# A change to a kernel

A Trainium2 kernel in raw Bass. Each change is traced through the code before it is run; then its result is given, and at the end why.

## The inputs

From the reference program:

~~~python
kernel_name = 'mk_gnn_preln_d1_gnn_r32_e89b06'
~~~

The reference program's inputs, by name, type and shape:

~~~text
x: float32 [3125, 128]
src: int32 [103125]
dst: int32 [103125]
edge_attr_64: float32 [103125, 64]
L0_gnn_Wf1: float32 [320, 128]
L0_gnn_bf1: float32 [128]
L0_gnn_Ws1: float32 [320, 128]
L0_gnn_bs1: float32 [128]
L0_gnn_gamma1: float32 [128]
L0_gnn_beta1: float32 [128]
L0_gnn_rmean1: float32 [128]
L0_gnn_rvar1: float32 [128]
L0_gnn_Wf2: float32 [320, 128]
L0_gnn_bf2: float32 [128]
L0_gnn_Ws2: float32 [320, 128]
L0_gnn_bs2: float32 [128]
L0_gnn_gamma2: float32 [128]
L0_gnn_beta2: float32 [128]
L0_gnn_rmean2: float32 [128]
L0_gnn_rvar2: float32 [128]
~~~

## The kernel

This version passes the check below. Parts that the changes do not touch are left out, as marked.

~~~python
from contextlib import ExitStack
import concourse.bass as bass
from concourse import mybir
F32 = mybir.dt.float32
I32 = mybir.dt.int32
ALU = mybir.AluOpType
ACT = mybir.ActivationFunctionType
AX_X = mybir.AxisListType.X
P = 128
WINDOW = 64
GROUP = 8
QUAD = 4
QUADS = GROUP // QUAD
UNIT = 5
BANK = 512
EPS = 1e-5
LAYERS = 2
def edge_groups(edges):
    return -(-edges // (P * GROUP))
def padded_nodes(nodes):
    return -(-(nodes + WINDOW + 1) // (P * UNIT)) * P * UNIT
def cgconv_kernel(nc, nodes, edges, x_rows, x_cols, src_cols, dst_cols, dst_row, edge_feats, w_src, w_dst,
                  w_edge, bias, params, out):
    F = x_rows.shape[1]
    FE = edge_feats.shape[0]
    C = 2 * F
    NODES = x_rows.shape[0]
    BLOCKS = NODES // P
    UNITS = BLOCKS // UNIT
    UCOLS = UNIT * P
    GROUPS = dst_cols.shape[1] // GROUP
    TILES = GROUPS * GROUP
    QN = GROUPS * QUADS
    GE = GROUP * P
    QC = QUAD * C
    CHUNKS = [(c, min(BANK, NODES - c)) for c in range(0, NODES, BANK)]
    NCH = len(CHUNKS)
    assert F == P and FE + WINDOW == P and GROUPS > 3
    source_table = [nc.dram_tensor(f"source_table{l}", (NODES, C), F32).ap() for l in range(LAYERS)]
    target_table = [nc.dram_tensor(f"target_table{l}", (NODES, C), F32).ap() for l in range(LAYERS)]
    with ExitStack() as ctx:
        def sb(name, shape, dt=F32):
            return ctx.enter_context(nc.sbuf_tensor(name, shape, dt))
        def sem(name):
            return ctx.enter_context(nc.semaphore(name))
        rows = sb("rows", [P, BLOCKS, F])
        xT = sb("xT", [P, NODES])
        hT = sb("hT", [P, NODES])
        sums = sb("sums", [P, NODES])
        counts = sb("counts", [P, NODES])
        inverse = sb("inverse", [P, NODES])
        update = sb("update", [P, 2, UCOLS])
        stats = sb("stats", [P, BLOCKS, 6])
        moments = sb("moments", [P, BLOCKS, 2])
        deviation = sb("deviation", [P, BLOCKS])
        rstd = sb("rstd", [P, BLOCKS])
        wsrc = sb("wsrc", [P, LAYERS, C])
        wdst = sb("wdst", [P, LAYERS, C])
# ... lines 59 to 65 left out
        ident = sb("ident", [P, P])
        ones = sb("ones", [P, P])
# ... lines 68 to 70 left out
        dst_i = sb("dst_i", [P, TILES], I32)
# ... lines 72 to 81 left out
        src_i = sb("src_i", [P, 2, GROUP], I32)
        gathered = sb("gathered", [P, 4, QC])
        z = sb("z", [P, 4, QC])
        soft = sb("soft", [P, 4, QC])
        message = sb("message", [P, 4, QUAD * F])
        onehot = sb("onehot", [P, 2, GROUP * WINDOW])
        clipped = sb("clipped", [P, 2, WINDOW])
        slot_i = sb("slot_i", [P, 2], I32)
        all_onehot = rows[:, :, :].rearrange("p b f -> p (b f)")
        ps = ctx.enter_context(nc.psum_tensor("ps", [P, 8 * BANK], F32))
        Z_AT = [0, QC]
        SUM_AT = [4 * BANK, 5 * BANK]
        CNT_AT = [6 * BANK, 7 * BANK]
        UNIT_AT = [0, 3 * BANK]
        x_landed = [sem(f"x_landed{u}") for u in range(UNITS)]
        xT_landed = sem("xT_landed")
        targets_landed = sem("targets_landed")
        source_weights_landed = sem("source_weights_landed")
        weights_landed = sem("weights_landed")
        params_landed = sem("params_landed")
        filled = sem("filled")
        constants_ready = sem("constants_ready")
# ... lines 104 to 130 left out
        z_added = sem("z_added")
        act_step = sem("act_step")
        logs_ready = sem("logs_ready")
        soft_ready = sem("soft_ready")
        gates_ready = sem("gates_ready")
        messages_ready = sem("messages_ready")
        onehot_ready = sem("onehot_ready")
        quads_summed = sem("quads_summed")
        sums_added = sem("sums_added")
        counted = sem("counted")
        inverted = sem("inverted")
        g_loaded = sem("g_loaded")
        g_open = sem("g_open")
        g_rows = sem("g_rows")
        g_z = sem("g_z")
        g_dve = sem("g_dve")
        g_act = sem("g_act")
        g_chunk = sem("g_chunk")
        g_added = sem("g_added")
        inverse_step = sem("inverse_step")
        update_half = sem("update_half")
        nodes_updated = sem("nodes_updated")
# ... lines 153 to 155 left out
        PLAN = [("t", 0, 0)]
# ... lines 157 to 161 left out
        def takes(eng_kind, item):
            return sum((k == "d") == (eng_kind == "dve") for k, *_ in PLAN[:PLAN.index(item) + 1])
        USES = [-(-GROUPS // 2), GROUPS // 2]
        def landings(layer, q, i):
            return i + (layer * USES[q] + 1)
        LAST_GROUP = GROUPS - 1
        SPARE = TILES - -(-edges // P)
        LAST_SLOT = 2 * (LAST_GROUP % 2) + 1
        assert SPARE < QUAD and (GROUPS < 4 or GROUPS % 2)
        def rows_value(layer, q, h, i):
            value = landings(layer, q, i) * 16 * QUAD
            if 2 * q + h == LAST_SLOT:
                last = isinstance(i, int) and 2 * i + q == LAST_GROUP
                value = value - 16 * SPARE * (layer + last)
            return value
        def table_unit(table, u):
            return table[u * UCOLS:(u + 1) * UCOLS, :].rearrange("(k p) c -> p k c", p=P)
        def wait_taken(eng, item):
            kind = "dve" if item[0] == "d" else "act"
            eng.wait_ge(dve_took if kind == "dve" else act_took, takes(kind, item))
        def stage_total(layer, s):
            return 16 * (layer + 1) * len(range(s, UNITS, 2))
        def stage(table, u):
            ring = gathered if table == 0 else z
            flat = ring[:, :, :].rearrange("p s c -> p (s c)")
            at = (u % 2) * UNIT * C
            return flat[:, at:at + UNIT * C].rearrange("p (k c) -> p k c", c=C)
        def stage_wait(eng, layer, table, u):
            before = layer * len(range(u % 2, UNITS, 2)) + u // 2
            if before:
                eng.wait_ge(stage_stored[table][u % 2], 16 * before)
        def run_groups(eng, step, ahead):
            peel = 2 + ahead // 2 * 2
            last = peel + (GROUPS - 1 - peel) // 2 * 2
            for g in range(peel):
                step(g, g % 2, g // 2)
            with eng.Fori(peel // 2, last // 2) as i:
                step(2 * i, 0, i)
                step(2 * i + 1, 1, i)
            for g in range(last, GROUPS + ahead):
                step(g, g % 2, g // 2)
        def is_sorted(eng):
            eng.wait_ge(flag_ready, 1)
            return eng.value_load(sorted_flag[0:1, 0:1], min_val=0, max_val=1)
        @block.sync
        def _(sp):
            for u in range(UNITS):
                sp.dma_start(rows[:, u * UNIT:(u + 1) * UNIT, :],
                             x_rows[u * UCOLS:(u + 1) * UCOLS, :].rearrange("(k p) f -> p k f", p=P))\
                    .then_inc(x_landed[u], 16)
            sp.dma_start(dst_i[:, :], dst_cols).then_inc(targets_landed, 16)
            sp.dma_start(wdst[:, :, :], w_dst.rearrange("l p c -> p l c")).then_inc(weights_landed, 16)
            for s in range(2):
                sp.dma_start(right[WINDOW:P, :, s, :], w_edge.rearrange("l p c -> p l c"))\
                    .then_inc(weights_landed, 16)
            sp.dma_start(biasb[:, :, :], bias.rearrange("l c -> (l c)").rearrange("(a l c) -> a l c", a=1, l=LAYERS)
                         .broadcast_to([P, LAYERS, C])).then_inc(weights_landed, 16)
            def store_table(layer, table, dram):
                for u in range(UNITS):
                    wait_taken(sp, ("sd"[table], layer, u))
                    sp.dma_start(table_unit(dram, u), stage(table, u)).then_inc(stage_stored[table][u % 2], 16)
            def load_edges(layer, g, q, i):
                if isinstance(g, int) and g < 2:
                    if layer:
                        sp.wait_ge(z_ready, layer * QN)
                        for s in range(4):
                            sp.wait_ge(rows_landed[s], rows_value(layer - 1, s // 2, s % 2, USES[s // 2] - 1))
# ... lines 229 to 241 left out
            def load_window(layer, g, q):
                first = sp.value_load(dst_i[0:1, bass.ds(g * GROUP, 1)], min_val=0, max_val=nodes - 1)
                sp.dma_start(right[0:WINDOW, layer, q, :], target_table[layer][bass.ds(first, WINDOW), :])\
                    .then_inc(window_landed[q], 16)
            def group_loads(layer):
                def step(g, q, i):
                    if not (isinstance(g, int) and g < 2):
                        load_edges(layer, g, q, i)
                    load_window(layer, g, q)
                return step
            def target_stored(layer):
                store_table(layer, 1, target_table[layer])
                for s in range(2):
                    sp.wait_ge(stage_stored[1][s], stage_total(layer, s))
            def general_loads(layer):
                with sp.Fori(0, TILES) as t:
                    T = t + layer * TILES
                    sp.wait_ge(g_added, T * NCH + 1)
                    sp.sem_inc(loads_open, 1)
                    sp.dma_start(slot_i[:, 0:1], src_cols[:, bass.ds(t, 1)],
                                 allow_slow_non_contiguous=True).then_inc(g_loaded, 16)
                    sp.dma_start(slot_i[:, 1:2], dst_cols[:, bass.ds(t, 1)],
                                 allow_slow_non_contiguous=True).then_inc(g_loaded, 16)
                    sp.dma_start(left[WINDOW:P, 0, 0:P], edge_feats[:, bass.ds(t * P, P)])\
                        .then_inc(g_loaded, 16)
# ... lines 267 to 294 left out
        def _(pool):
            nc.gpsimd.memset(eps[:, :], EPS).then_inc(constants_ready, 1)
            nc.gpsimd.memset(ones[:, :], 1.0).then_inc(constants_ready, 1)
            nc.gpsimd.memset(ident[:, :], 0.0).then_inc(filled, 1)
            pool.wait_ge(filled, 1)
            nc.gpsimd.affine_select(out=ident[:, :], in_=ident[:, :], compare_op=ALU.not_equal, fill=1.0,
                                    base=0, pattern=[[-1, P]], channel_multiplier=1)\
                .then_inc(constants_ready, 1)
            nc.gpsimd.iota(part_id[:, :], [[0, 1]], base=0, channel_multiplier=1,
                           allow_small_or_imprecise_dtypes=True).then_inc(constants_ready, 1)
            nc.gpsimd.iota(node_ids[:, :], [[1, NODES]], base=0, channel_multiplier=0,
                           allow_small_or_imprecise_dtypes=True).then_inc(constants_ready, 1)
            nc.gpsimd.memset(counts[:, :], 0.0).then_inc(constants_ready, 1)
            nc.gpsimd.memset(inverse[:, :], 1.0).then_inc(constants_ready, 1)
            nc.gpsimd.memset(sums[:, :], 0.0).then_inc(g_added, 1)
            def gathers(layer):
                def step(g, q, i):
                    pool.wait_ge(src_landed[q], 16 * landings(layer, q, i))
                    for h in range(QUADS):
                        n = g * QUADS + h + layer * QN
                        slot = 2 * q + h
                        if not (isinstance(n, int) and n < 4):
                            pool.wait_ge(z_added, n - 3)
                        pool.sem_inc(gather_open, 1)
                        last = isinstance(g, int) and g == LAST_GROUP and h == QUADS - 1
                        for k in range(QUAD - SPARE * last):
                            t = h * QUAD + k
                            pool.indirect_dma_start(
                                out=gathered[:, slot, k * C:(k + 1) * C], out_offset=None,
                                in_=source_table[layer],
                                in_offset=bass.IndirectOffsetOnAxis(ap=src_i[:, q, t:t + 1], axis=0))\
                                .then_inc(rows_landed[slot], 16)
                return step
            def general_gathers(layer):
                with pool.Fori(0, TILES) as t:
                    T = t + layer * TILES
                    pool.wait_ge(g_loaded, (T + 1) * 48)
                    pool.sem_inc(g_open, 1)
                    for k, table in enumerate((source_table, target_table)):
                        pool.indirect_dma_start(
                            out=gathered[:, 0, k * C:(k + 1) * C], out_offset=None, in_=table[layer],
                            in_offset=bass.IndirectOffsetOnAxis(ap=slot_i[:, k:k + 1], axis=0))\
                            .then_inc(g_rows, 16)
            flag = None
            for layer in range(LAYERS):
                if layer:
                    pool.wait_ge(update_half, layer * UNITS)
                    nc.gpsimd.memset(sums[:, :], 0.0).then_inc(cleared, 1)
                for s in range(2):
                    pool.wait_ge(stage_stored[0][s], stage_total(layer, s))
                if flag is None:
                    flag = is_sorted(pool)
                with pool.If(flag == 1):
                    run_groups(pool, gathers(layer), 0)
                with pool.Else():
                    general_gathers(layer)
        @block.scalar
        def _(act):
            act.dma_start(par[:, :, :], params).then_inc(params_landed, 16)
            act.dma_start(wsrc[:, :, :], w_src.rearrange("l p c -> p l c")).then_inc(source_weights_landed, 16)
            act.wait_ge(params_landed, 16)
            act.wait_ge(constants_ready, 1)
            nc.scalar.activation(spread[:, :], par[:, :, 3], ACT.Sqrt, bias=eps[:, 0:1]).then_inc(spread_done, 1)
            def take_rows(u):
                act.wait_ge(unit_made, PLAN.index(("t", 0, u)) + 1)
                at = UNIT_AT[PLAN.index(("t", 0, u)) % 2]
                nc.scalar.activation(hT[:, u * UCOLS:(u + 1) * UCOLS], ps[:, at:at + UCOLS], ACT.Relu)\
                    .then_inc(act_took, 1)
            for u in range(UNITS):
                act.wait_ge(moments_ready, (u + 1) * UNIT)
                blocks = slice(u * UNIT, (u + 1) * UNIT)
                nc.scalar.activation(deviation[:, blocks], moments[:, blocks, 1], ACT.Sqrt, bias=eps[:, 0:1])\
                    .then_inc(deviation_ready, 1)
            nc.scalar.preload_act_table_set("natural_log_exp_and_others")
            def take_source(layer, u):
                i = PLAN.index(("s", layer, u))
                act.wait_ge(unit_made, i + 1)
                stage_wait(act, layer, 0, u)
                at = UNIT_AT[i % 2]
                nc.scalar.activation(stage(0, u), ps[:, at:at + UNIT * C].rearrange("p (k c) -> p k c", c=C),
                                     ACT.Copy).then_inc(act_took, 1)
            def softplus_gates(layer):
                def gate(n, s):
                    act.wait_ge(soft_ready, n + 1)
                    half = soft[:, s, :].rearrange("p (t c) -> p t c", c=C)[:, :, 0:F]
                    nc.scalar.activation(half, half, ACT.Exp, scale=-1.0).then_inc(gates_ready, 1)
                def step(g, q, i):
                    for h in range(QUADS):
                        n = g * QUADS + h + layer * QN
                        s = 2 * q + h
                        if not (isinstance(g, int) and g >= GROUPS):
                            act.wait_ge(z_added, n + 1)
                            if not (isinstance(n, int) and n < 4):
                                act.wait_ge(messages_ready, n - 3)
                            nc.scalar.activation(soft[:, s, :], z[:, s, :], ACT.Abs).then_inc(act_step, 1)
                            act.wait_ge(act_step, 2 * n + 1)
                            nc.scalar.activation(soft[:, s, :], soft[:, s, :], ACT.Exp, scale=-1.0)\
                                .then_inc(act_step, 1)
                            act.wait_ge(act_step, 2 * n + 2)
                            nc.scalar.activation(soft[:, s, :], soft[:, s, :], ACT.Ln, bias=1.0)\
                                .then_inc(logs_ready, 1)
                            if not (isinstance(g, int) and g == 0 and h == 0):
                                gate(n - 1, (s - 1) % 4)
                        elif g == GROUPS and h == 0:
                            gate(n - 1, (s - 1) % 4)
                return step
            def general_softplus(layer):
                with act.Fori(0, TILES) as t:
                    T = t + layer * TILES
                    act.wait_ge(g_dve, T * 5 + 2)
                    nc.scalar.activation(soft[:, 0, 0:C], z[:, 1, 0:C], ACT.Abs).then_inc(g_act, 1)
                    act.wait_ge(g_act, T * 4 + 1)
                    nc.scalar.activation(soft[:, 0, 0:C], soft[:, 0, 0:C], ACT.Exp, scale=-1.0).then_inc(g_act, 1)
                    act.wait_ge(g_act, T * 4 + 2)
                    nc.scalar.activation(soft[:, 0, 0:C], soft[:, 0, 0:C], ACT.Ln, bias=1.0).then_inc(g_act, 1)
                    act.wait_ge(g_dve, T * 5 + 4)
                    nc.scalar.activation(soft[:, 0, 0:F], soft[:, 0, 0:F], ACT.Exp, scale=-1.0).then_inc(g_act, 1)
            flag = None
            for layer in range(LAYERS):
                for kind, l, u in PLAN:
                    if l == layer and kind == "t":
                        take_rows(u)
                    elif l == layer and kind == "s":
                        take_source(layer, u)
                if flag is None:
                    flag = is_sorted(act)
                with act.If(flag == 1):
                    run_groups(act, softplus_gates(layer), 1)
                with act.Else():
                    general_softplus(layer)
        @block.vector
        def _(dve):
            def row_moments(u):
                dve.wait_ge(x_landed[u], 16)
                for b in range(u * UNIT, (u + 1) * UNIT):
                    nc.vector.bn_stats(stats[:, b, :], rows[:, b, :]).then_inc(stats_ready, 1)
                for b in range(u * UNIT, (u + 1) * UNIT):
                    dve.wait_ge(stats_ready, b + 1)
                    nc.vector.bn_aggr(moments[:, b, :], stats[:, b, :]).then_inc(moments_ready, 1)
            def norm_rows(u):
                dve.wait_ge(deviation_ready, u + 1)
                blocks = slice(u * UNIT, (u + 1) * UNIT)
                nc.vector.reciprocal(rstd[:, blocks], deviation[:, blocks]).then_inc(rstd_ready, 1)
                dve.wait_ge(rstd_ready, u + 1)
                for b in range(u * UNIT, (u + 1) * UNIT):
                    nc.vector.tensor_scalar(rows[:, b, :], rows[:, b, :], moments[:, b, 0:1], rstd[:, b:b + 1],
                                            ALU.subtract, ALU.mult).then_inc(normed, 1)
# ... lines 442 to 450 left out
            dve.wait_ge(targets_landed, 16)
            nc.vector.tensor_copy(dst_f[:, :], dst_i[:, :]).then_inc(base_step, 1)
            nc.vector.tensor_copy(base_row[0:1, :], dst_i[0:1, 0:TILES:GROUP]).then_inc(base_row_ready, 1)
            dve.wait_ge(base_spread, 1)
            nc.vector.tensor_copy(base[:, :], ps[:, CNT_AT[1]:CNT_AT[1] + GROUPS]).then_inc(base_step, 1)
            dve.wait_ge(base_step, 2)
            dve.wait_ge(constants_ready, 7)
            nc.vector.tensor_scalar(window_ids[:, :], base[:, :], part_id[:, 0:1], None, ALU.add)\
                .then_inc(base_step, 1)
            nc.vector.tensor_tensor(dst_rel[:, :].rearrange("p (g t) -> p g t", t=GROUP),
                                    dst_f[:, :].rearrange("p (g t) -> p g t", t=GROUP),
                                    base[:, :].unsqueeze(2).broadcast_to([P, GROUPS, GROUP]),
                                    ALU.subtract).then_inc(base_step, 1)
            dve.wait_ge(base_step, 4)
            nc.vector.tensor_scalar(in_window[:, :], dst_rel[:, :], 0.0, None, ALU.is_ge).then_inc(base_step, 1)
            dve.wait_ge(base_step, 5)
            nc.vector.scalar_tensor_tensor(out=in_window[:, :], in0=dst_rel[:, :], scalar=float(WINDOW - 1),
# ... lines 468 to 474 left out
            for ap in (wdst[:, :, 0:F], biasb[:, :, 0:F]):
                nc.vector.tensor_scalar(ap, ap, -1.0, None, ALU.mult).then_inc(weights_ready, 1)
            edge_gate = right[WINDOW:P, :, :, :].rearrange("p l s c -> p (l s) c")[:, :, 0:F]
            nc.vector.tensor_scalar(edge_gate, edge_gate, -1.0, None, ALU.mult).then_inc(weights_ready, 1)
            dve.wait_ge(weights_ready, 4)
            def batch_norms():
                dve.wait_ge(spread_done, 1)
                nc.vector.reciprocal(scale[:, :], spread[:, :]).then_inc(affine_step, 1)
                dve.wait_ge(affine_step, 1)
                nc.vector.tensor_tensor(scale[:, :], scale[:, :], par[:, :, 0], ALU.mult).then_inc(affine_step, 1)
                dve.wait_ge(affine_step, 2)
                nc.vector.tensor_tensor(meanscale[:, :], scale[:, :], par[:, :, 2], ALU.mult).then_inc(affine_step, 1)
                dve.wait_ge(affine_step, 3)
                nc.vector.tensor_tensor(shift[:, :], par[:, :, 1], meanscale[:, :], ALU.subtract)\
                    .then_inc(affine_step, 1)
                dve.wait_ge(affine_step, 4)
            def take_target(layer):
                for u in range(UNITS):
                    i = PLAN.index(("d", layer, u))
                    dve.wait_ge(unit_made, i + 1)
                    stage_wait(dve, layer, 1, u)
                    at = UNIT_AT[i % 2]
                    nc.vector.tensor_tensor(stage(1, u),
                                            ps[:, at:at + UNIT * C].rearrange("p (k c) -> p k c", c=C),
                                            biasb[:, layer, :].unsqueeze(1).broadcast_to([P, UNIT, C]),
                                            ALU.add).then_inc(dve_took, 1)
            def messages(layer):
                def spread_targets(g, q, i):
                    dve.wait_ge(dst_landed[q], 16 * landings(layer, q, i))
                    if not (isinstance(g, int) and g < 2):
                        dve.wait_ge(z_ready, (g - 1) * QUADS + layer * QN)
                    nc.vector.tensor_scalar(left[0:WINDOW, q, :], dst_b[:, q, :],
                                            window_ids[0:WINDOW, bass.ds(g, 1)], None, ALU.is_equal)\
                        .then_inc(spread_ready, 1)
                def add_rows(n, k, s):
                    dve.wait_ge(z_ready, n + 1)
                    dve.wait_ge(rows_landed[s], k)
                    at = Z_AT[s % 2]
                    nc.vector.tensor_tensor(z[:, s, :], ps[:, at:at + QC], gathered[:, s, :], ALU.add)\
                        .then_inc(z_added, 1)
                def softplus(n, s):
                    dve.wait_ge(logs_ready, n + 1)
                    nc.vector.scalar_tensor_tensor(out=soft[:, s, :], in0=z[:, s, :], scalar=0.0,
                                                   in1=soft[:, s, :], op0=ALU.max, op1=ALU.add)\
                        .then_inc(soft_ready, 1)
                def product(n, s, early):
                    dve.wait_ge(gates_ready, n + 1)
                    if not early:
                        dve.wait_ge(quads_summed, n - 3)
                    halves = soft[:, s, :].rearrange("p (t c) -> p t c", c=C)
                    nc.vector.tensor_tensor(message[:, s, :].rearrange("p (t f) -> p t f", f=F),
                                            halves[:, :, 0:F], halves[:, :, F:C], ALU.mult)\
                        .then_inc(messages_ready, 1)
                def edge_onehot(g, q):
                    if not (isinstance(g, int) and g < 2):
                        dve.wait_ge(quads_summed, (g - 1) * QUADS + layer * QN)
                    nc.vector.tensor_tensor(
                        onehot[:, q, :].rearrange("p (t w) -> p t w", w=WINDOW),
                        node_ids[:, 0:WINDOW].unsqueeze(1).broadcast_to([P, GROUP, WINDOW]),
                        dst_rel[:, bass.ds(g * GROUP, GROUP)].unsqueeze(2).broadcast_to([P, GROUP, WINDOW]),
                        ALU.is_equal).then_inc(onehot_ready, 1)
                def add_sums(g, q):
                    first = dve.value_load(dst_i[0:1, bass.ds(g * GROUP, 1)], min_val=0, max_val=nodes - 1)
                    dve.wait_ge(quads_summed, (g + 1) * QUADS + layer * QN)
                    if isinstance(g, int) and g + layer == 0:
                        dve.wait_ge(g_added, 1)
                    else:
                        dve.wait_ge(sums_added, g + layer * GROUPS)
                    if layer == 0:
                        win = counts[:, bass.ds(first, WINDOW)]
                        nc.vector.tensor_tensor(win, win, ps[:, CNT_AT[q]:CNT_AT[q] + WINDOW], ALU.add)\
                            .then_inc(counted, 1)
                    win = sums[:, bass.ds(first, WINDOW)]
                    nc.vector.tensor_tensor(win, win, ps[:, SUM_AT[q]:SUM_AT[q] + WINDOW], ALU.add)\
                        .then_inc(sums_added, 1)
                    if layer == 0:
                        dve.wait_ge(counted, 2 * g + 1)
                        nc.vector.tensor_scalar(clipped[:, q, :], counts[:, bass.ds(first, WINDOW)], 1.0, None,
                                                ALU.max).then_inc(counted, 1)
                        dve.wait_ge(counted, 2 * g + 2)
                        nc.vector.reciprocal(inverse[:, bass.ds(first, WINDOW)], clipped[:, q, :])\
                            .then_inc(inverted, 1)
                def step(g, q, i):
                    known = isinstance(g, int)
                    if known and g == 0:
                        spread_targets(0, 0, 0)
                    if not (known and g >= GROUPS - 1):
                        spread_targets(g + 1, 1 - q, i + q)
                    for h in range(QUADS):
                        n = g * QUADS + h + layer * QN
                        own = g * QUADS + h if known else QN // 2
                        s = 2 * q + h
                        if own < QN:
                            add_rows(n, rows_value(layer, q, h, i), s)
                        if 1 <= own <= QN:
                            softplus(n - 1, (s - 1) % 4)
                        if 2 <= own <= QN + 1:
                            product(n - 2, (s - 2) % 4, own - 2 < 4 and layer == 0)
                    if not (known and g >= GROUPS):
                        edge_onehot(g, q)
                    if not (known and not 2 <= g < GROUPS + 2):
                        add_sums(g - 2, q)
                return step
            def general_messages(layer):
                dve.wait_ge(constants_ready, 7)
                with dve.Fori(0, TILES) as t:
                    T = t + layer * TILES
                    dve.wait_ge(g_z, T + 1)
                    dve.wait_ge(g_rows, (T + 1) * 32)
                    nc.vector.tensor_tensor(z[:, 0, 0:C], ps[:, 0:C], gathered[:, 0, 0:C], ALU.add)\
                        .then_inc(g_dve, 1)
                    dve.wait_ge(g_dve, T * 5 + 1)
                    nc.vector.tensor_tensor(z[:, 1, 0:C], z[:, 0, 0:C], gathered[:, 0, C:2 * C], ALU.add)\
                        .then_inc(g_dve, 1)
                    nc.vector.tensor_scalar(all_onehot, node_ids[:, :], dst_f[:, bass.ds(t, 1)], None,
                                            ALU.is_equal).then_inc(g_dve, 1)
                    dve.wait_ge(g_act, T * 4 + 3)
                    nc.vector.scalar_tensor_tensor(out=soft[:, 0, 0:C], in0=z[:, 1, 0:C], scalar=0.0,
                                                   in1=soft[:, 0, 0:C], op0=ALU.max, op1=ALU.add)\
                        .then_inc(g_dve, 1)
                    dve.wait_ge(g_act, T * 4 + 4)
                    nc.vector.tensor_tensor(message[:, 0, 0:F], soft[:, 0, 0:F], soft[:, 0, F:C], ALU.mult)\
                        .then_inc(g_dve, 1)
                    for c, (at, width) in enumerate(CHUNKS):
                        dve.wait_ge(g_chunk, T * NCH + c + 1)
                        if layer == 0:
                            nc.vector.tensor_tensor(counts[:, at:at + width], counts[:, at:at + width],
                                                    ps[:, CNT_AT[0]:CNT_AT[0] + width], ALU.add)
                        nc.vector.tensor_tensor(sums[:, at:at + width], sums[:, at:at + width],
                                                ps[:, SUM_AT[0]:SUM_AT[0] + width], ALU.add)\
                            .then_inc(g_added, 1)
                    dve.wait_ge(g_added, (T + 1) * NCH + 1)
            def update_nodes(layer):
                for u in range(UNITS):
                    cols = slice(u * UCOLS, (u + 1) * UCOLS)
                    i = layer * UNITS + u
                    nc.vector.scalar_tensor_tensor(out=update[:, u % 2, :], in0=sums[:, cols],
                                                   scalar=scale[:, layer:layer + 1], in1=inverse[:, cols],
                                                   op0=ALU.mult, op1=ALU.mult).then_inc(update_half, 1)
                    dve.wait_ge(update_half, i + 1)
                    nc.vector.scalar_tensor_tensor(out=hT[:, cols], in0=update[:, u % 2, :],
                                                   scalar=shift[:, layer:layer + 1], in1=hT[:, cols],
                                                   op0=ALU.add, op1=ALU.add).then_inc(nodes_updated, 1)
            flag = None
            for layer in range(LAYERS):
# ... lines 620 to 632 left out
                    flag = is_sorted(dve)
                for s in range(2):
                    dve.wait_ge(stage_stored[1][s], stage_total(layer, s))
                with dve.If(flag == 1):
                    run_groups(dve, messages(layer), 2)
                    dve.wait_ge(sums_added, (layer + 1) * GROUPS)
                    dve.wait_ge(inverted, GROUPS)
                with dve.Else():
                    general_messages(layer)
                    dve.wait_ge(g_added, (layer + 1) * TILES * NCH + 1)
                    if layer == 0:
                        nc.vector.tensor_scalar(inverse[:, :], counts[:, :], 1.0, None, ALU.max)\
                            .then_inc(inverse_step, 1)
                        dve.wait_ge(inverse_step, 1)
                        nc.vector.reciprocal(inverse[:, :], inverse[:, :]).then_inc(inverse_step, 1)
                    dve.wait_ge(inverse_step, 2)
                update_nodes(layer)
        @block.tensor
        def _(pe):
            def make(i):
                kind, layer, u = PLAN[i]
                if i >= 2:
                    wait_taken(pe, PLAN[i - 2])
                at = UNIT_AT[i % 2]
                if kind == "t":
                    pe.wait_ge(normed, (u + 1) * UNIT)
                elif layer:
                    pe.wait_ge(nodes_updated, (layer - 1) * UNITS + u + 1)
                else:
                    wait_taken(pe, ("t", 0, u))
                for k in range(UNIT):
                    b = u * UNIT + k
                    if kind == "t":
                        last = nc.tensor.transpose(ps[:, at + k * P:at + (k + 1) * P], rows[:, b, :], ident[:, :])
                    else:
                        last = nc.tensor.matmul(ps[:, at + k * C:at + (k + 1) * C], hT[:, b * P:(b + 1) * P],
                                                (wsrc if kind == "s" else wdst)[:, layer, :],
                                                start=True, stop=True)
                last.then_inc(unit_made, 1)
            def index_products():
                pe.wait_ge(base_row_ready, 1)
                nc.tensor.matmul(ps[:, CNT_AT[1]:CNT_AT[1] + GROUPS], ones[0:1, :], base_row[0:1, :],
                                 start=True, stop=True).then_inc(base_spread, 1)
                pe.wait_ge(in_window_ready, 1)
                nc.tensor.matmul(ps[0:1, CNT_AT[1] + GROUPS:CNT_AT[1] + GROUPS + 1], in_window_n[:, 0:1],
                                 ones[:, 0:1], start=True, stop=True).then_inc(in_window_summed, 1)
            def products(layer):
                def multiply(g, q, i, h):
                    n = g * QUADS + h + layer * QN
                    if h == 0:
                        pe.wait_ge(feats_landed[q], 16 * landings(layer, q, i))
                        pe.wait_ge(window_landed[q], 16 * landings(layer, q, i))
                        pe.wait_ge(spread_ready, g + (layer * GROUPS + 1))
                    if not (isinstance(n, int) and n < 2):
                        pe.wait_ge(z_added, n - 1)
                    for k in range(QUAD):
                        e = (h * QUAD + k) * P
                        last = nc.tensor.matmul(ps[:, Z_AT[h] + k * C:Z_AT[h] + (k + 1) * C],
                                                left[:, q, e:e + P], right[:, layer, q, :],
                                                start=True, stop=True)
                    last.then_inc(z_ready, 1)
                def add_up(g, q, h):
                    n = g * QUADS + h + layer * QN
                    s = 2 * q + h
                    pe.wait_ge(messages_ready, n + 1)
                    if h == 0:
                        pe.wait_ge(onehot_ready, g + (layer * GROUPS + 1))
                        if not (isinstance(g, int) and g + layer * GROUPS < 2):
                            pe.wait_ge(sums_added, g + (layer * GROUPS - 1))
                    for k in range(QUAD):
                        t = h * QUAD + k
                        hot = onehot[:, q, t * WINDOW:(t + 1) * WINDOW]
                        if layer == 0:
                            nc.tensor.matmul(ps[:, CNT_AT[q]:CNT_AT[q] + WINDOW], ones[:, :], hot,
                                             start=(t == 0), stop=(t == GROUP - 1))
                        last = nc.tensor.matmul(ps[:, SUM_AT[q]:SUM_AT[q] + WINDOW],
                                                message[:, s, k * F:(k + 1) * F], hot,
                                                start=(t == 0), stop=(t == GROUP - 1))
                    last.then_inc(quads_summed, 1)
                def step(g, q, i):
                    known = isinstance(g, int)
                    for h in range(QUADS):
                        if not (known and g >= GROUPS):
                            multiply(g, q, i, h)
                        if not (known and g < 2):
                            add_up(g - 2, q, h)
                return step
            def general_products(layer):
                with pe.Fori(0, TILES) as t:
                    T = t + layer * TILES
                    pe.wait_ge(g_loaded, (T + 1) * 48)
                    nc.tensor.matmul(ps[:, 0:C], left[WINDOW:P, 0, 0:P], right[WINDOW:P, layer, 0, :],
                                     start=True, stop=True).then_inc(g_z, 1)
                    pe.wait_ge(g_dve, (T + 1) * 5)
                    for c, (at, width) in enumerate(CHUNKS):
                        pe.wait_ge(g_added, T * NCH + (c + 1))
                        if layer == 0:
                            nc.tensor.matmul(ps[:, CNT_AT[0]:CNT_AT[0] + width], ones[:, :],
                                             all_onehot[:, at:at + width], start=True, stop=True)
                        nc.tensor.matmul(ps[:, SUM_AT[0]:SUM_AT[0] + width], message[:, 0, 0:F],
                                         all_onehot[:, at:at + width], start=True, stop=True)\
                            .then_inc(g_chunk, 1)
            pe.wait_ge(constants_ready, 3)
            flag = None
            for layer in range(LAYERS):
                for i, (kind, l, u) in enumerate(PLAN):
                    if l == layer:
                        if layer == 0 and kind == "s" and u == 0:
                            pe.wait_ge(weights_ready, 1)
                        if layer == 0 and kind == "d" and u == 0:
                            index_products()
                            pe.wait_ge(weights_ready, 4)
                        make(i)
                for item in PLAN:
                    if item[1] == layer and item[0] != "t" and item[2] == UNITS - 1:
                        wait_taken(pe, item)
                if flag is None:
                    flag = is_sorted(pe)
                with pe.If(flag == 1):
                    run_groups(pe, products(layer), 2)
                with pe.Else():
                    general_products(layer)
def laid_out(x, src, dst, edge_attr_64, weights):
    import numpy as np
    nodes, edges = x.shape[0], src.shape[0]
    NN, TILES = padded_nodes(nodes), edge_groups(edges) * GROUP
    x_rows = np.zeros((NN, x.shape[1]), x.dtype)
    x_rows[:nodes] = x
    s = np.zeros((TILES * P,), np.int32)
    s[:edges] = src
    d = np.full((TILES * P,), NN - 1, np.int32)
    d[:edges] = dst
    e = np.zeros((edge_attr_64.shape[1], TILES * P), edge_attr_64.dtype)
    e[:, :edges] = edge_attr_64.T
    F = x.shape[1]
    w = [np.concatenate([weights[f"Wf{l}"], weights[f"Ws{l}"]], axis=1) for l in (1, 2)]
    return {
        "x_rows": x_rows,
        "x_cols": np.ascontiguousarray(x_rows.T),
        "src_cols": np.ascontiguousarray(s.reshape(TILES, P).T),
        "dst_cols": np.ascontiguousarray(d.reshape(TILES, P).T),
        "dst_row": d,
        "edge_feats": e,
        "w_src": np.stack([m[F:2 * F] for m in w]),
        "w_dst": np.stack([m[:F] for m in w]),
        "w_edge": np.stack([m[2 * F:] for m in w]),
        "bias": np.stack([np.concatenate([weights[f"bf{l}"], weights[f"bs{l}"]]) for l in (1, 2)]),
        "params": np.ascontiguousarray(np.stack(
            [np.stack([weights[f"{n}{l}"] for n in ("gamma", "beta", "rmean", "rvar")], axis=1) for l in (1, 2)],
            axis=1)),
    }
def kernel(**inputs):
# ... lines 785 to 790 left out
    nodes, edges = a["x"].shape[0], a["src"].shape[0]
    nc = bacc.Bacc("TRN2", target_bir_lowering=False, num_devices=1)
    args = {n: nc.dram_tensor(n, v.shape, mybir.dt.from_np(v.dtype), kind="ExternalInput").ap()
            for n, v in arrays.items()}
    out = nc.dram_tensor("out", arrays["x_cols"].shape, F32, kind="ExternalOutput").ap()
    cgconv_kernel(nc, nodes, edges, out=out, **args)
# ... lines 797 to 799 left out
~~~

## The check

Each version is built for the chip and then run in the instruction-level simulator with its race detector on. The run must end, and the outputs must be finite and agree with the reference within bounds. A version can fail by a data race, a semaphore race, a deadlock, NaN or inf, wrong values, a read of memory that it has not written, or a refusal by the build. The simulator fills memory that was never written with NaN and refuses most reads of bytes that still belong to an earlier tile.

## Change 1, to the kernel above

~~~diff
--- before.py
+++ after.py
@@ -49,6 +49,7 @@
         sums = sb("sums", [P, NODES])
         counts = sb("counts", [P, NODES])
         inverse = sb("inverse", [P, NODES])
+        inverse_rows = sb("inverse_rows", [P, BLOCKS])
         update = sb("update", [P, 2, UCOLS])
         stats = sb("stats", [P, BLOCKS, 6])
         moments = sb("moments", [P, BLOCKS, 2])
@@ -85,7 +86,6 @@
         soft = sb("soft", [P, 4, QC])
         message = sb("message", [P, 4, QUAD * F])
         onehot = sb("onehot", [P, 2, GROUP * WINDOW])
-        clipped = sb("clipped", [P, 2, WINDOW])
         slot_i = sb("slot_i", [P, 2], I32)
         all_onehot = rows[:, :, :].rearrange("p b f -> p (b f)")
         ps = ctx.enter_context(nc.psum_tensor("ps", [P, 8 * BANK], F32))
@@ -93,6 +93,7 @@
         SUM_AT = [4 * BANK, 5 * BANK]
         CNT_AT = [6 * BANK, 7 * BANK]
         UNIT_AT = [0, 3 * BANK]
+        INVERSE_SLOTS = 4
         x_landed = [sem(f"x_landed{u}") for u in range(UNITS)]
         xT_landed = sem("xT_landed")
         targets_landed = sem("targets_landed")
@@ -137,8 +138,11 @@
         onehot_ready = sem("onehot_ready")
         quads_summed = sem("quads_summed")
         sums_added = sem("sums_added")
-        counted = sem("counted")
-        inverted = sem("inverted")
+        group_counted = sem("group_counted")
+        counts_added = sem("counts_added")
+        counts_turned = sem("counts_turned")
+        inverse_made = sem("inverse_made")
+        inverse_taken = sem("inverse_taken")
         g_loaded = sem("g_loaded")
         g_open = sem("g_open")
         g_rows = sem("g_rows")
@@ -167,7 +171,7 @@
         LAST_GROUP = GROUPS - 1
         SPARE = TILES - -(-edges // P)
         LAST_SLOT = 2 * (LAST_GROUP % 2) + 1
-        assert SPARE < QUAD and (GROUPS < 4 or GROUPS % 2)
+        assert SPARE < QUAD
         def rows_value(layer, q, h, i):
             value = landings(layer, q, i) * 16 * QUAD
             if 2 * q + h == LAST_SLOT:
@@ -305,7 +309,6 @@
             nc.gpsimd.iota(node_ids[:, :], [[1, NODES]], base=0, channel_multiplier=0,
                            allow_small_or_imprecise_dtypes=True).then_inc(constants_ready, 1)
             nc.gpsimd.memset(counts[:, :], 0.0).then_inc(constants_ready, 1)
-            nc.gpsimd.memset(inverse[:, :], 1.0).then_inc(constants_ready, 1)
             nc.gpsimd.memset(sums[:, :], 0.0).then_inc(g_added, 1)
             def gathers(layer):
                 def step(g, q, i):
@@ -409,6 +412,12 @@
                     nc.scalar.activation(soft[:, 0, 0:C], soft[:, 0, 0:C], ACT.Ln, bias=1.0).then_inc(g_act, 1)
                     act.wait_ge(g_dve, T * 5 + 4)
                     nc.scalar.activation(soft[:, 0, 0:F], soft[:, 0, 0:F], ACT.Exp, scale=-1.0).then_inc(g_act, 1)
+            def take_inverse():
+                for c, (at, width) in enumerate(CHUNKS):
+                    act.wait_ge(inverse_made, c + 1)
+                    bank = c % INVERSE_SLOTS * BANK
+                    nc.scalar.activation(inverse[:, at:at + width], ps[:, bank:bank + width], ACT.Copy)\
+                        .then_inc(inverse_taken, 1)
             flag = None
             for layer in range(LAYERS):
                 for kind, l, u in PLAN:
@@ -422,6 +431,8 @@
                     run_groups(act, softplus_gates(layer), 1)
                 with act.Else():
                     general_softplus(layer)
+                if layer == 0:
+                    take_inverse()
         @block.vector
         def _(dve):
             def row_moments(u):
@@ -454,7 +465,7 @@
             dve.wait_ge(base_spread, 1)
             nc.vector.tensor_copy(base[:, :], ps[:, CNT_AT[1]:CNT_AT[1] + GROUPS]).then_inc(base_step, 1)
             dve.wait_ge(base_step, 2)
-            dve.wait_ge(constants_ready, 7)
+            dve.wait_ge(constants_ready, 6)
             nc.vector.tensor_scalar(window_ids[:, :], base[:, :], part_id[:, 0:1], None, ALU.add)\
                 .then_inc(base_step, 1)
             nc.vector.tensor_tensor(dst_rel[:, :].rearrange("p (g t) -> p g t", t=GROUP),
@@ -498,6 +509,12 @@
                                             ps[:, at:at + UNIT * C].rearrange("p (k c) -> p k c", c=C),
                                             biasb[:, layer, :].unsqueeze(1).broadcast_to([P, UNIT, C]),
                                             ALU.add).then_inc(dve_took, 1)
+            def invert_counts():
+                dve.wait_ge(counts_turned, 1)
+                nc.vector.tensor_scalar(inverse_rows[:, :], ps[:, CNT_AT[0]:CNT_AT[0] + BLOCKS], 1.0, None, ALU.max)\
+                    .then_inc(inverse_step, 1)
+                dve.wait_ge(inverse_step, 1)
+                nc.vector.reciprocal(inverse_rows[:, :], inverse_rows[:, :]).then_inc(inverse_step, 1)
             def messages(layer):
                 def spread_targets(g, q, i):
                     dve.wait_ge(dst_landed[q], 16 * landings(layer, q, i))
@@ -540,26 +557,25 @@
                         dve.wait_ge(g_added, 1)
                     else:
                         dve.wait_ge(sums_added, g + layer * GROUPS)
-                    if layer == 0:
-                        win = counts[:, bass.ds(first, WINDOW)]
-                        nc.vector.tensor_tensor(win, win, ps[:, CNT_AT[q]:CNT_AT[q] + WINDOW], ALU.add)\
-                            .then_inc(counted, 1)
                     win = sums[:, bass.ds(first, WINDOW)]
                     nc.vector.tensor_tensor(win, win, ps[:, SUM_AT[q]:SUM_AT[q] + WINDOW], ALU.add)\
                         .then_inc(sums_added, 1)
-                    if layer == 0:
-                        dve.wait_ge(counted, 2 * g + 1)
-                        nc.vector.tensor_scalar(clipped[:, q, :], counts[:, bass.ds(first, WINDOW)], 1.0, None,
-                                                ALU.max).then_inc(counted, 1)
-                        dve.wait_ge(counted, 2 * g + 2)
-                        nc.vector.reciprocal(inverse[:, bass.ds(first, WINDOW)], clipped[:, q, :])\
-                            .then_inc(inverted, 1)
+                def add_counts(g, q):
+                    first = dve.value_load(dst_i[0:1, bass.ds(g * GROUP, 1)], min_val=0, max_val=nodes - 1)
+                    dve.wait_ge(group_counted, g + 1)
+                    if not (isinstance(g, int) and g == 0):
+                        dve.wait_ge(counts_added, g)
+                    win = counts[:, bass.ds(first, WINDOW)]
+                    nc.vector.tensor_tensor(win, win, ps[:, CNT_AT[q]:CNT_AT[q] + WINDOW], ALU.add)\
+                        .then_inc(counts_added, 1)
                 def step(g, q, i):
                     known = isinstance(g, int)
                     if known and g == 0:
                         spread_targets(0, 0, 0)
                     if not (known and g >= GROUPS - 1):
                         spread_targets(g + 1, 1 - q, i + q)
+                    if layer == 0 and known and g == GROUPS:
+                        add_counts(g - 1, 1 - q)
                     for h in range(QUADS):
                         n = g * QUADS + h + layer * QN
                         own = g * QUADS + h if known else QN // 2
@@ -570,13 +586,17 @@
                             softplus(n - 1, (s - 1) % 4)
                         if 2 <= own <= QN + 1:
                             product(n - 2, (s - 2) % 4, own - 2 < 4 and layer == 0)
+                        if layer == 0 and own == QN:
+                            invert_counts()
                     if not (known and g >= GROUPS):
                         edge_onehot(g, q)
+                    if layer == 0 and not (known and not 1 <= g < GROUPS):
+                        add_counts(g - 1, 1 - q)
                     if not (known and not 2 <= g < GROUPS + 2):
                         add_sums(g - 2, q)
                 return step
             def general_messages(layer):
-                dve.wait_ge(constants_ready, 7)
+                dve.wait_ge(constants_ready, 6)
                 with dve.Fori(0, TILES) as t:
                     T = t + layer * TILES
                     dve.wait_ge(g_z, T + 1)
@@ -608,6 +628,8 @@
                 for u in range(UNITS):
                     cols = slice(u * UCOLS, (u + 1) * UCOLS)
                     i = layer * UNITS + u
+                    if layer == 0:
+                        dve.wait_ge(inverse_taken, -(-(u + 1) * UCOLS // BANK))
                     nc.vector.scalar_tensor_tensor(out=update[:, u % 2, :], in0=sums[:, cols],
                                                    scalar=scale[:, layer:layer + 1], in1=inverse[:, cols],
                                                    op0=ALU.mult, op1=ALU.mult).then_inc(update_half, 1)
@@ -636,16 +658,11 @@
                 with dve.If(flag == 1):
                     run_groups(dve, messages(layer), 2)
                     dve.wait_ge(sums_added, (layer + 1) * GROUPS)
-                    dve.wait_ge(inverted, GROUPS)
                 with dve.Else():
                     general_messages(layer)
                     dve.wait_ge(g_added, (layer + 1) * TILES * NCH + 1)
                     if layer == 0:
-                        nc.vector.tensor_scalar(inverse[:, :], counts[:, :], 1.0, None, ALU.max)\
-                            .then_inc(inverse_step, 1)
-                        dve.wait_ge(inverse_step, 1)
-                        nc.vector.reciprocal(inverse[:, :], inverse[:, :]).then_inc(inverse_step, 1)
-                    dve.wait_ge(inverse_step, 2)
+                        invert_counts()
                 update_nodes(layer)
         @block.tensor
         def _(pe):
@@ -676,6 +693,24 @@
                 pe.wait_ge(in_window_ready, 1)
                 nc.tensor.matmul(ps[0:1, CNT_AT[1] + GROUPS:CNT_AT[1] + GROUPS + 1], in_window_n[:, 0:1],
                                  ones[:, 0:1], start=True, stop=True).then_inc(in_window_summed, 1)
+            def turn_counts():
+                for b in range(BLOCKS):
+                    last = nc.tensor.matmul(ps[:, CNT_AT[0] + b:CNT_AT[0] + b + 1],
+                                            counts[0:1, b * P:(b + 1) * P], ones[0:1, 0:1], start=True, stop=True)
+                last.then_inc(counts_turned, 1)
+            def spread_inverse(chunks):
+                pe.wait_ge(inverse_step, 2)
+                for c in chunks:
+                    if c >= INVERSE_SLOTS:
+                        pe.wait_ge(inverse_taken, c - INVERSE_SLOTS + 1)
+                    at, width = CHUNKS[c]
+                    bank = c % INVERSE_SLOTS * BANK
+                    for k in range(0, width, P):
+                        b = (at + k) // P
+                        last = nc.tensor.matmul(ps[:, bank + k:bank + k + P],
+                                                inverse_rows[:, b:b + 1].broadcast_to([P, P]),
+                                                ident[:, :], start=True, stop=True)
+                    last.then_inc(inverse_made, 1)
             def products(layer):
                 def multiply(g, q, i, h):
                     n = g * QUADS + h + layer * QN
@@ -702,20 +737,35 @@
                     for k in range(QUAD):
                         t = h * QUAD + k
                         hot = onehot[:, q, t * WINDOW:(t + 1) * WINDOW]
-                        if layer == 0:
-                            nc.tensor.matmul(ps[:, CNT_AT[q]:CNT_AT[q] + WINDOW], ones[:, :], hot,
-                                             start=(t == 0), stop=(t == GROUP - 1))
                         last = nc.tensor.matmul(ps[:, SUM_AT[q]:SUM_AT[q] + WINDOW],
                                                 message[:, s, k * F:(k + 1) * F], hot,
                                                 start=(t == 0), stop=(t == GROUP - 1))
                     last.then_inc(quads_summed, 1)
+                def count(g, q):
+                    pe.wait_ge(onehot_ready, g + 1)
+                    if not (isinstance(g, int) and g < 2):
+                        pe.wait_ge(counts_added, g - 1)
+                    for t in range(GROUP):
+                        last = nc.tensor.matmul(ps[:, CNT_AT[q]:CNT_AT[q] + WINDOW], ones[:, :],
+                                                onehot[:, q, t * WINDOW:(t + 1) * WINDOW],
+                                                start=(t == 0), stop=(t == GROUP - 1))
+                    last.then_inc(group_counted, 1)
                 def step(g, q, i):
                     known = isinstance(g, int)
+                    if layer == 0 and known and g == GROUPS:
+                        count(g - 1, 1 - q)
+                        pe.wait_ge(counts_added, GROUPS)
+                        turn_counts()
                     for h in range(QUADS):
                         if not (known and g >= GROUPS):
                             multiply(g, q, i, h)
+                            if layer == 0 and h == 1 and not (known and g < 1):
+                                count(g - 1, 1 - q)
                         if not (known and g < 2):
                             add_up(g - 2, q, h)
+                    if layer == 0 and known and g == GROUPS:
+                        pe.wait_ge(z_added, QN)
+                        spread_inverse(range(min(NCH, INVERSE_SLOTS)))
                 return step
             def general_products(layer):
                 with pe.Fori(0, TILES) as t:
@@ -750,8 +800,16 @@
                     flag = is_sorted(pe)
                 with pe.If(flag == 1):
                     run_groups(pe, products(layer), 2)
+                    if layer == 0:
+                        spread_inverse(range(min(NCH, INVERSE_SLOTS), NCH))
                 with pe.Else():
                     general_products(layer)
+                    if layer == 0:
+                        pe.wait_ge(g_added, TILES * NCH + 1)
+                        turn_counts()
+                        spread_inverse(range(NCH))
+                if layer == 0:
+                    pe.wait_ge(inverse_taken, NCH)
 def laid_out(x, src, dst, edge_attr_64, weights):
     import numpy as np
     nodes, edges = x.shape[0], src.shape[0]
~~~

### Trace

1. Hunks in order.
- `inverse_rows` [P, BLOCKS] is added and `clipped` [P, 2, 64] is dropped.
- `INVERSE_SLOTS = 4` is added. Semaphores `counted` and `inverted` go; `group_counted`, `counts_added`, `counts_turned`, `inverse_made` and `inverse_taken` come.
- The parity part of the GROUPS assert goes.
- The memset of `inverse` goes, and two waits of 7 on `constants_ready` become 6.
- ACT gains `take_inverse` (PSUM banks 0 to 3 into `inverse`).
- DVE gains `invert_counts` (bank 6 into `inverse_rows`) and `add_counts` (bank 6 or 7 into `counts`); `add_sums` loses its count work.
- `update_nodes` waits on `inverse_taken`.
- PE gains `turn_counts`, `spread_inverse` and `count`; `add_up` loses its count matmuls.

2. Geometry: F = 128, C = 256, QC = 1024. Z regions are banks 0-1 and 2-3, SUM banks 4 and 5, CNT banks 6 and 7. UNIT regions start at banks 0 and 3 and take 1280 columns each. The passing version satisfied the old assert with `GROUPS > 3`, so G is odd and at least 5 on these inputs. For `ahead` = 2, `peel` is 4 and `last` is G-1. Steps G-1, G and G+1 are therefore static, and `g == GROUPS` is met exactly once.

3. `constants_ready`: the increments are eps 1, ones 2, ident 3, part_id 4, node_ids 5, counts 6. The wait of 6 thus covers `counts`. PE's wait of 3 covers `ones` and `ident`. All come from one queue. Could something still wait for 7? None does in the printed lines.

4. `inverse` lost its memset; who writes it first? `take_inverse` copies every chunk of `CHUNKS`, which tile 0..NODES. `update_nodes` waits for `-(-(u + 1) * UCOLS // BANK)`: u = 0 gives ceil(640/512) = 2 chunks (1024 columns), u = 1 gives 3 (1536 against 1280), and the last u gives NCH. Layer 1 has no wait, but the same engine has already waited for NCH. Covered.

5. `count(g-1, 1-q)` on PE. At step 1, group 0 goes to bank 6 and waits `onehot_ready` 1. At step 2, group 1 goes to bank 7 and waits for 2. At step 3, group 2 goes to bank 6 and waits `onehot_ready` 3 and `counts_added` 1, so group 0 has been read. For general g, `counts_added` g-1 means group g-2, the previous owner of the bank. At step G, q = 1, so group G-1 goes to bank 6, the correct parity. Bank 7 once held `base` and the window sum; the `base` copy is a DVE instruction that precedes the onehots which PE awaits, and PE passes `is_sorted` first. The lines that read the window sum are left out.

6. Can `edge_onehot` overwrite a onehot that `count` still reads? It waits `quads_summed, (g - 1) * QUADS`, so group g-2 has been summed. `count(g-2)` was issued in PE step g-1, ahead of `add_up(g-2)` in step g. The Trainium skill's TensorE page states that matmuls start and complete in program order, so that increment covers the count matmuls. No overwrite.

7. `add_counts` on DVE: step 1 adds group 0 and step 2 adds group 1 after `counts_added` 1. That is the read-after-write wait which overlapping windows need. `first` is loaded separately in both functions, so `add_sums` keeps its own. `targets_landed` is already waited on that engine.

8. Deadlock in a middle trip g. PE `multiply(g,1)` waits `z_added` 2g, from DVE step g-1. `count(g-1)` then waits `onehot_ready` g (end of DVE step g-1) and `counts_added` g-2 (DVE step g-2). `add_up(g-2)` needs `messages_ready` 2g-2, made in DVE step g-1. In DVE step g, `add_rows` needs this PE step's `multiply`, `edge_onehot(g)` needs `add_up(g-2)`, and `add_counts(g-1)` needs `count(g-1)`. No PE item needs DVE step g itself. The order advances.

9. The tail, step G. PE `count(G-1)` needs `onehot_ready` G, from the end of DVE step G-1. PE then waits `counts_added` G. DVE step G begins with `add_counts(G-1)`, which needs only `group_counted` G from PE. At the end of DVE step G-1, `add_sums(G-3)` and `add_counts(G-2)` need PE step G-1 only. PE runs `turn_counts`; DVE reaches `invert_counts` after `softplus(QN-1)` and `product(QN-2)`. Those need ACT logs QN, gates QN-1 and `quads_summed` QN-5, all earlier work. `own == QN` holds only at h = 0 of step G; a symbolic trip has `own = QN // 2`, so there is one call. PE's `add_up(G-2)` needs messages up to QN-2 from DVE step G-1. `spread_inverse` then needs `inverse_step` 2, issued before DVE waits for `quads_summed` 2(G-1), which PE has already posted. No cycle.

10. ACT reaches `take_inverse` after its last gate, which needs `soft_ready` QN from DVE step G h = 0. `product(QN-1)` at h = 1 needs that gate, not the inverse. PE step G+1 needs it too, without needing `inverse_taken`. Only the remaining chunks (4 and up) wait `inverse_taken` c-3, after PE's groups end. It closes.

11. PSUM conflicts. `spread_inverse` writes Z banks 0 to 3 after `pe.wait_ge(z_added, QN)`, so every DVE Z read is over. Chunk 4 reuses bank 0 after `inverse_taken` 1. ACT reads bank c while PE writes another bank, and DVE uses 4 to 6. Bank 6: `turn_counts` starts after `counts_added` G, and DVE reads it after `counts_turned`; PE does not write it again on the sorted path. The next layer's banks 0 to 5 are guarded by `pe.wait_ge(inverse_taken, NCH)` and, for SUM banks, by `nodes_updated`.

12. Values. `counts` rows are identical across partitions because the stationary is `ones[:, :]`. `turn_counts` gives out[p, b] = counts[0, b*128 + p] with K = 1, M = 128, N = 1. Each `start=True` clears bits of bank 6 but not data, and no accumulation continues there, so all BLOCKS columns survive. After max and reciprocal, `spread_inverse` gives out[m, n] = sum over k of inv[k, b] * ident[k, n] = inv[n, b], for every m. `at + k` is a multiple of 128, so b is exact. Unvisited nodes have count 0, giving 1, which matches the removed memset.

13. Legality. The broadcast stationary has step 0 in its free dimension; dim 0 still steps one partition. The Trainium skill does not say such a stationary is refused. Each spread output is 128 columns inside one bank. ACT and DVE may read PSUM. `Copy` is already used on ACT and sits in every table set. The in-place reciprocal has its wait on `inverse_step` 1. SBUF grows by 4 * BLOCKS bytes and loses 512, and three net semaphores are added.

14. General branch. PE waits `g_added` TILES*NCH + 1 before reading `counts`. The `counts` add carries no increment, but the `sums` add behind it does, on a queue the skill calls strict FIFO, and the last one is covered. `turn_counts`, `spread_inverse(range(NCH))` and `take_inverse` follow; banks 0 to 3 have no live DVE read. Both branches leave the same semaphore totals.

15. Forecast: no fault is found. The riskiest new access is the spread into the Z banks while the pipeline drains; `pe.wait_ge(z_added, QN)` closes its start and `pe.wait_ge(inverse_taken, NCH)` its end. The residual doubt is the builder's view of the zero-step stationary and of the extra loaded registers. A pass is expected.

Verdict before the run: it passes the check (chance of passing: 84 in 100).

### Result

The version passed the check.

## Why change 1 passed

A near version failed with a data race:

~~~text
PsumBankConflict: PSUM bank conflict (core 0): PE WRITE(ps) and the earlier Activation READ(ps) both use PSUM bank 3, partitions 0-31, and nothing orders them: the earlier instruction is Activation instruction #830 and engine PE is only synchronized with Activation instructions through #829.
Prior Instruction I-1157 : ACT Activation wait:S[inverse_made]>=4 out=[dt.float32@inverse_set+1536:[[3200, 128], [1, 512]]] in=[dt.float32@ps_set+1536:[[4096, 128], [1, 512]], 0, 1, 0] func=ActivationFunctionType.Copy  update:S[inverse_taken]++1
[cut]
~~~

From that version to this one:

~~~diff
--- before.py
+++ after.py
@@ -809,4 +809,6 @@
                         turn_counts()
                         spread_inverse(range(NCH))
+                if layer == 0:
+                    pe.wait_ge(inverse_taken, NCH)
 def laid_out(x, src, dst, edge_attr_64, weights):
     import numpy as np
~~~

The rule, from the message and the Trainium skill's PSUM page: two engines may not touch one PSUM bank in the same partitions unless something orders them.

The riskiest place is the end of layer 0. ACT's `take_inverse` reads banks 0 to 3, and PE then starts layer 1, whose `make` writes at `UNIT_AT = [0, 3 * BANK]`.

In the near version the last PE wait on the reads is weaker. The message's row pitch of 3200 gives 7 chunks. `spread_inverse` waits `inverse_taken, c - INVERSE_SLOTS + 1`, at most 3 (c = 6), so PE is ordered after chunks 0 to 2 only. The blamed read waits `inverse_made` >= 4, so it is chunk 3 in bank 3: #830, with PE synchronized through #829.

`nodes_updated` does not help early units: DVE waits `inverse_taken` 2 for u = 0 and 3 for u = 1. The message does not name the PE instruction; it is likely an odd-`i` unit of layer 1, which starts in bank 3.

The added `pe.wait_ge(inverse_taken, NCH)` makes PE wait for all seven reads. Before the spread, `pe.wait_ge(z_added, QN)` ends the DVE reads of the Z banks; its removal was not run.

The trace in hindsight. Step 11 decided it: it names `pe.wait_ge(inverse_taken, NCH)` as the guard of the next layer's banks, and step 15 names it again as closing the riskiest access.

One false step: 14, "Both branches leave the same semaphore totals". The sorted branch leaves `group_counted` and `counts_added` at GROUPS, the general branch leaves both at 0; the inverse hand-off semaphores, such as `inverse_taken` at NCH, end equal. Nothing later depends on the difference.

Steps 5 and 11 touch left-out lines: the reader of the window sum, and most of PLAN.

The pass settles step 15's doubt about the builder accepting the zero-step stationary and the extra loaded registers; it settles neither for a chip.

To carry over. When a change lends PSUM banks to a new hand-off, check that the next writer of each bank waits for the last read of it; a ring wait of `c - SLOTS + 1` leaves the final reads uncovered.
